# A change to a kernel

A Trainium2 kernel in raw Bass. Each change is traced through the code before it is run; then its result is given, and at the end why.

## The inputs

From the reference program:

~~~python
kernel_name = 'mk_decoder_postln_d1_seqx_r8_070c0b'
~~~

The reference program's inputs, by name, type and shape:

~~~text
x: float32 [4, 256, 128]
ctx_512: float32 [4, 64, 64]
L0_attn_key: float32 [4, 128, 128]
L0_attn_value: float32 [4, 128, 128]
L0_attn_time_maa_x: float32 [128]
L0_attn_time_maa_w: float32 [128]
L0_attn_time_maa_k: float32 [128]
L0_attn_time_maa_v: float32 [128]
L0_attn_time_maa_r: float32 [128]
L0_attn_time_maa_w1: float32 [128, 128]
L0_attn_time_maa_w2: float32 [4, 32, 128]
L0_attn_time_decay: float32 [128]
L0_attn_time_decay_w1: float32 [128, 64]
L0_attn_time_decay_w2: float32 [64, 128]
L0_attn_time_faaaa: float32 [2, 64]
L0_attn_W_r: float32 [128, 128]
L0_attn_W_k: float32 [128, 128]
L0_attn_W_v: float32 [128, 128]
L0_attn_W_o: float32 [128, 128]
L0_attn_ln_w: float32 [128]
L0_attn_ln_b: float32 [128]
L0_xattn_Wk: float32 [128, 128]
L0_xattn_bk: float32 [128]
L0_xattn_Wq: float32 [128, 128]
L0_xattn_bq: float32 [128]
L0_xattn_Wv: float32 [128, 128]
L0_xattn_bv: float32 [128]
L0_xattn_Wck: float32 [64, 128]
L0_xattn_bck: float32 [128]
L0_xattn_Wcq: float32 [128, 128]
L0_xattn_bcq: float32 [128]
L0_xattn_Wcv: float32 [64, 128]
L0_xattn_bcv: float32 [128]
L0_xattn_Wp: float32 [128, 128]
L0_xattn_bp: float32 [128]
L0_ffn_Wqkv: float32 [6, 128, 3072]
L0_ffn_q_scale: float32 [6, 64]
L0_ffn_k_scale: float32 [6, 64]
L0_ffn_Wo: float32 [6, 1024, 128]
L0_ffn_ln_g: float32 [6, 128]
L0_ffn_ln_b: float32 [6, 128]
L0_ffn_W1: float32 [6, 128, 682]
L0_ffn_b1: float32 [6, 682]
L0_ffn_W2: float32 [6, 341, 128]
L0_ffn_b2: float32 [6, 128]
~~~

## The kernel

This version passes the check below. Parts that the changes do not touch are left out, as marked.

~~~python
from contextlib import ExitStack
import concourse.bass as bass
from concourse import mybir
F32 = mybir.dt.float32
BF16 = mybir.dt.bfloat16
I32 = mybir.dt.int32
ALU = mybir.AluOpType
ACT = mybir.ActivationFunctionType
AX_X = mybir.AxisListType.X
P = 128
B, T = 4, 256
N = B * T
TILES = T // P
HALF = 512
# ... lines 15 to 17 left out
XH, XD, CTX, CC = 16, 8, 64, 64
XPAD = 32
HG = 4
DEPTH, LH, LD, WIN = 6, 16, 64, 32
PAIRS = LH // 2
SEG = WIN + P
INNER = 341
FC = [(0, 128), (128, 128), (256, 85)]
QK_SCALE = 8.0
# ... lines 27 to 31 left out
        def sb(name, shape, dt=F32):
            return ctx.enter_context(nc.sbuf_tensor(name, shape, dt))
        def sem(name):
            return ctx.enter_context(nc.semaphore(name))
        psum = ctx.enter_context(nc.psum_tensor("psum", [P, 8 * HALF], F32))
        ps = [psum[:, i * HALF:(i + 1) * HALF] for i in range(8)]
        g = {
            "sb": sb, "sem": sem, "ps": ps, "psum": psum, "t": t, "ctx": ctx,
            "ident": sb("identity", [P, P]), "identb": sb("identity_bf16", [P, P], BF16),
            "ones": sb("channel_mean", [P, P]), "blk": sb("head_mean", [P, P]), "eps": sb("epsilons", [P, 4]),
            "X": sb("X", [P, N]), "Z": sb("Z", [P, N]),
# ... lines 43 to 52 left out
def layer_norm(nc, g, name, src, dst, out=None):
    ps = g["ps"]
    with ExitStack() as scope:
        xc = scope.enter_context(nc.sbuf_tensor(f"{name}_xc", [P, N], F32))
        sq = scope.enter_context(nc.sbuf_tensor(f"{name}_sq", [P, N], F32))
# ... lines 58 to 60 left out
        col = [slice(c * HALF, (c + 1) * HALF) for c in range(2)]
# ... lines 62 to 95 left out
def time_mix(nc, g, scope):
    ps, t, sem = g["ps"], g["t"], g["sem"]
    def sb(name, shape, dt=F32):
        return scope.enter_context(nc.sbuf_tensor(f"tm_{name}", shape, dt))
    x = sb("x", [P, N])
    vec = sb("vec", [P, 9])
# ... lines 102 to 109 left out
    V = sb("V", [P, N])
# ... lines 111 to 116 left out
    S = sb("S", [P, 4 * HALF])
    SX = sb("SX", [P, 2 * HALF])
    Y = sb("Y", [P, N])
# ... lines 120 to 123 left out
    col = [slice(c * HALF, (c + 1) * HALF) for c in range(2)]
# ... lines 125 to 155 left out
    def _(dve):
# ... lines 157 to 185 left out
        for lv in range(1, LEVELS):
# ... lines 187 to 196 left out
            nc.vector.tensor_tensor(halves(suf)[:, :, 0, :], halves(suf)[:, :, 0, :],
                                    wv[:, :, 1:2].broadcast_to([P, n, mm]), ALU.mult).then_inc(s["suf"], 1)
            nc.vector.tensor_tensor(halves(pre)[:, :, 1, :], halves(pre)[:, :, 1, :],
                                    wv[:, :, 0:1].broadcast_to([P, n, mm]), ALU.mult).then_inc(s["pre"], 1)
            nxt = bp[1 + (lv - 1) % 2]
            nc.vector.tensor_tensor(nxt[:, :n].rearrange("p (n o) -> p n o", o=1), wv[:, :, 0:1], wv[:, :, 1:2],
                                    ALU.mult).then_inc(s["bpr"], 1)
# ... lines 204 to 206 left out
            nc.vector.tensor_tensor(rp[lv % 2][:, :, :], R2[:, :, :],
                                    pre[:, :].rearrange("p (o n) -> p o n", o=1).broadcast_to([P, RH, N]),
                                    ALU.mult).then_inc(s["rpr"], 1)
            select(lv - 1, lv - 1)
        select(LEVELS - 1, LEVELS - 1)
        for c in range(2):
            dve.wait_ge(s["yev"], c + 1)
            dve.wait_ge(s["mean"], c + 1)
            nc.vector.tensor_tensor(yc[:, col[c]], Y[:, col[c]], ps[c][:, :], ALU.subtract).then_inc(s["centred"], 1)
        for c in range(2):
            dve.wait_ge(s["centred"], c + 1)
            dve.wait_ge(s["rstd"], c + 1)
            nc.vector.tensor_tensor(yc[:, col[c]], yc[:, col[c]], sq[:, col[c]], ALU.mult).then_inc(s["yn"], 1)
            dve.wait_ge(s["yn"], c + 1)
            nc.vector.tensor_scalar(yc[:, col[c]], yc[:, col[c]], vec[:, 7:8], vec[:, 8:9], ALU.mult, ALU.add).then_inc(s["yna"], 1)
        for c in range(2):
            dve.wait_ge(s["ops"], c + 1)
            nc.vector.tensor_tensor(g["Z"][:, col[c]], x[:, col[c]], ps[4 + c][:, :], ALU.add)
    @block.scalar
    def _(act):
        for c in range(2):
            act.wait_ge(s["m1"], c + 1)
            nc.scalar.activation(m[:, col[c]], ps[c][:, :], ACT.Tanh).then_inc(s["mt"], 1)
        for c in range(2):
            act.wait_ge(s["lps"], c + 1)
            nc.scalar.activation(m[0:64, col[c]], ps[c][0:64, :], ACT.Tanh).then_inc(s["lev"], 1)
        for c in range(2):
            act.wait_ge(s["kps"], c + 1)
            nc.scalar.copy(K[:, col[c]], ps[2 + c][:, :]).then_inc(s["kev"], 1)
        for c in range(2):
            act.wait_ge(s["dps"], c + 1)
            nc.scalar.activation(w[:, col[c]], ps[c][:, :], ACT.Exp, bias=vec[:, 5:6]).then_inc(s["dev"], 1)
            act.wait_ge(s["dev"], c + 1)
            nc.scalar.activation(w[:, col[c]], w[:, col[c]], ACT.Exp, scale=-1.0).then_inc(s["wev"], 1)
        for c in range(2):
            act.wait_ge(s["vps"], c + 1)
            nc.scalar.copy(V[:, col[c]], ps[4 + c][:, :]).then_inc(s["vev"], 1)
        act.wait_ge(s["prep"], 1)
        for c in range(2):
            act.wait_ge(s["rps"], c + 1)
            for h in range(RH):
                r = slice(h * RD, (h + 1) * RD)
                nc.scalar.copy(R2[r, h, col[c]], ps[6 + c][r, :]).then_inc(s["rev"], 1)
        nc.scalar.preload_act_table_set(LN_EXP)
        act.wait_ge(s["gps"], LEVELS + 1)
        for c in range(2):
            nc.scalar.copy(SX[:, col[c]], ps[c][:, :]).then_inc(s["xev"], 1)
        for c in range(2):
            act.wait_ge(s["yps"], c + 1)
            nc.scalar.copy(Y[:, col[c]], ps[4 + c][:, :]).then_inc(s["yev"], 1)
        for c in range(2):
            act.wait_ge(s["centred"], c + 1)
            nc.scalar.activation(sq[:, col[c]], yc[:, col[c]], ACT.Square).then_inc(s["squared"], 1)
        for c in range(2):
            act.wait_ge(s["var"], c + 1)
            nc.scalar.activation(sq[:, col[c]], ps[2 + c][:, :], ACT.Ln, bias=g["eps"][:, 1:2]).then_inc(s["logvar"], 1)
        for c in range(2):
            act.wait_ge(s["logvar"], c + 1)
            nc.scalar.activation(sq[:, col[c]], sq[:, col[c]], ACT.Exp, scale=-0.5).then_inc(s["rstd"], 1)
    @block.tensor
    def _(pe):
        pe.wait_ge(s["in"], 64)
        pe.wait_ge(s["xxx"], 1)
        for c in range(2):
            nc.tensor.matmul(ps[c][:, :], W["w1"], yc[:, col[c]], start=True, stop=True).then_inc(s["m1"], 1)
        for f in range(4):
            for c in range(2):
                pe.wait_ge(s["mt"], c + 1 if f else 2)
                q = slice(32 * f, 32 * f + 32)
                nc.tensor.matmul(ps[2 * f + c][:, :], W["w2"][q, :], m[q, col[c]], start=True, stop=True).then_inc(s["m2"], 1)
        pe.wait_ge(s["addx"], 1)
        for c in range(2):
            nc.tensor.matmul(ps[c][0:64, :], dw1, mixed[:, 0, col[c]], start=True, stop=True).then_inc(s["lps"], 1)
        pe.wait_ge(s["addx"], 2)
        for c in range(2):
            nc.tensor.matmul(ps[2 + c][:, :], W["k"], mixed[:, 1, col[c]], start=True, stop=True).then_inc(s["kps"], 1)
        for c in range(2):
            pe.wait_ge(s["lev"], c + 1)
            nc.tensor.matmul(ps[c][:, :], dw2[:, :], m[0:64, col[c]], start=True, stop=True).then_inc(s["dps"], 1)
        pe.wait_ge(s["addx"], 3)
        for c in range(2):
# ... lines 288 to 290 left out
            o.then_inc(s["vps"], 1)
        pe.wait_ge(s["addx"], 4)
        for c in range(2):
            nc.tensor.matmul(ps[6 + c][:, :], W["r"], mixed[:, 3, col[c]], start=True, stop=True).then_inc(s["rps"], 1)
        def scores(step, kk, rr):
            for bi in range(B * TILES):
                tok = slice(bi * P, (bi + 1) * P)
                o = nc.tensor.matmul(ps[4 * (step % 2) + bi // 2][:, (bi % 2) * 2 * P:(bi % 2 + 1) * 2 * P],
                                     kk[:, tok], rr[:, :, tok], start=True, stop=True)
            o.then_inc(s["gps"], 1)
# ... lines 301 to 304 left out
        pe.wait_ge(s["vev"], 2)
# ... lines 306 to 316 left out
        for b in range(B):
# ... lines 318 to 322 left out
        for c in range(2):
            for b in (2 * c, 2 * c + 1):
                for h in range(RH):
                    r = slice(h * RD, (h + 1) * RD)
                    o0 = (b % 2) * T
                    vt = lambda i: V[:, (b * TILES + i) * P + h * RD:(b * TILES + i) * P + (h + 1) * RD]
                    st = lambda i: S[:, ((b * TILES + i) * RH + h) * P:((b * TILES + i) * RH + h + 1) * P]
                    nc.tensor.matmul(ps[4 + c][r, o0:o0 + P], vt(0), st(0), start=True, stop=True)
                    nc.tensor.matmul(ps[4 + c][r, o0 + P:o0 + T], vt(0), SX[:, (b * RH + h) * P:(b * RH + h + 1) * P], start=True, stop=False)
                    o = nc.tensor.matmul(ps[4 + c][r, o0 + P:o0 + T], vt(1), st(1), start=False, stop=True)
            o.then_inc(s["yps"], 1)
        for c in range(2):
            pe.wait_ge(s["yev"], c + 1)
            nc.tensor.matmul(ps[c][:, :], g["blk"][:, :], Y[:, col[c]], start=True, stop=True).then_inc(s["mean"], 1)
        for c in range(2):
            pe.wait_ge(s["squared"], c + 1)
            nc.tensor.matmul(ps[2 + c][:, :], g["blk"][:, :], sq[:, col[c]], start=True, stop=True).then_inc(s["var"], 1)
        for c in range(2):
            pe.wait_ge(s["yna"], c + 1)
            nc.tensor.matmul(ps[4 + c][:, :], W["o"], yc[:, col[c]], start=True, stop=True).then_inc(s["ops"], 1)
def cross_attention(nc, g, scope):
    ps, t, sem, X, Z = g["ps"], g["t"], g["sem"], g["X"], g["Z"]
    ident, identb = g["ident"], g["identb"]
    GROUPS = XH // HG
    VW = XH * XPAD
    SCALE = XD ** -0.5
    def sb(name, shape, dt=F32):
        return scope.enter_context(nc.sbuf_tensor(f"xa_{name}", shape, dt))
    wts = sb("wts", [P, 3 * P + VW + GROUPS * P])
    cw = sb("cw", [CC, P + VW])
    vec = sb("vec", [P, 5])
# ... lines 354 to 542 stand in the diff
    STEPS = DEPTH * B
    def sb(name, shape, dt=F32):
        return scope.enter_context(nc.sbuf_tensor(f"la_{name}", shape, dt))
    Wqkv = sb("Wqkv", [P, PAIRS, 3 * P])
    Wo = sb("Wo", [P, PAIRS, P])
    W1 = sb("W1", [P, 2 * INNER])
    W2 = sb("W2", [P, len(FC), P])
    vec = sb("vec", [P, 9])
    qks = sb("qks", [P, DEPTH, 2, 2 * LD])
    tc = sb("tc", [P, 2, TILES, 2 * P])
    tab = sb("tab", [P, DEPTH * 2 * HALF])
    mask = sb("mask", [P, TILES, 2 * SEG], BF16)
    xs = sb("xs", [P, T])
    V = sb("V", [P, 4, TILES, P])
    t1, t2, sq, qk = ([sb(f"{n}{i}", [P, HALF]) for i in range(2)] for n in ("t1", "t2", "sq", "qk"))
    ss, rn = ([sb(f"{n}{i}", [P, 8]) for i in range(2)] for n in ("ss", "rn"))
    qT = [sb(f"qT{i}", [P, T]) for i in range(2)]
    kz = [sb(f"kz{i}", [P, 2, T]) for i in range(2)]
    pr = [sb(f"pr{i}", [P, TILES * 2 * SEG]) for i in range(2)]
    mx, sm, rc = ([sb(f"{n}{i}", [P, 4]) for i in range(2)] for n in ("mx", "sm", "rc"))
    PT = [sb(f"PT{i}", [P, 2, T]) for i in range(2)]
    PW = [sb(f"PW{i}", [P, 2, WIN]) for i in range(2)]
    OT = sb("OT", [P, PAIRS, T])
    xf, xc, sqf = sb("xf", [P, T]), sb("xc", [P, T]), sb("sqf", [P, T])
    av, gt = sb("av", [P, len(FC), T]), sb("gt", [P, len(FC), T])
    per_pair = ["proj", "t1", "t2", "ss", "ssg", "sq", "vev", "ln", "rn", "rot", "qk", "tr", "tev", "sc", "max", "nmx", "exp",
                "rc", "pn", "pt", "ptev", "pwev", "pv", "otev"]
    per_step = ["xs", "wo", "x1", "xf", "mean", "xc", "sqf", "var", "lnv", "rstd", "xn", "xng", "hg", "av", "gb", "gelu", "hs", "w2", "x2"]
    s = {n: sem(f"la_{n}") for n in per_pair + per_step + ["in", "tabs", "zero", "x0", "wo_in", "ff_in"]}
    w_in = [sem(f"la_wqkv_in{p}") for p in range(PAIRS)]
    block = scope.enter_context(nc.Block())
    banks = g["psum"][:, 0:TILES * HALF].rearrange("p (t c) -> p t c", t=TILES)
    qk_banks, v_banks = banks[:, :, 0:2 * P], banks[:, :, 2 * P:3 * P]
    sc_banks = g["psum"][:, 3 * HALF:5 * HALF].rearrange("p (t c) -> p t c", t=TILES)[:, :, 0:2 * SEG] \
# ... lines 577 to 580 left out
    def run(eng, slot):
        for p in range(PAIRS):
            slot(0, p, lambda d: p >= d, False)
        with eng.Fori(1, STEPS) as j:
            for p in range(PAIRS):
                slot(j, p, lambda d: True, True)
        for p in range(PAIRS):
            slot(STEPS, p, lambda d: p < d, True)
    @block.sync
    def _(sp):
# ... lines 591 to 593 left out
        def load(layer, pair_wait, wo_wait, x2_wait):
# ... lines 595 to 605 left out
            sp.dma_start(vec[:, :], t["la_vec"][layer]).then_inc(s["ff_in"], 16)
# ... lines 607 to 610 left out
    def _(pe):
        pe.wait_ge(s["in"], 48)
        pe.wait_ge(s["zero"], 4)
        def slot(j, p, live, tail):
            k = PAIRS * j + p
            if live(0):
                if p == 0:
                    pe.wait_ge(s["xs"], 2 * j + 2)
                pe.wait_ge(w_in[p], 16 * (j // B) + 16)
                if live(1):
                    pe.wait_ge(s["t2"], k)
                    pe.wait_ge(s["vev"], k)
# ... lines 623 to 625 left out
            if tail and p == 3:
                pe.wait_ge(s["wo_in"], 16 * ((j - 1) // B) + 16)
# ... lines 628 to 631 left out
            if live(1):
                pe.wait_ge(s["qk"], k)
# ... lines 634 to 645 left out
            if live(3):
                pe.wait_ge(s["pn"], k - 2)
# ... lines 648 to 651 left out
                for h in range(2):
                    for i in range(TILES):
                        c0 = (2 * i + h) * SEG + WIN
# ... lines 655 to 657 left out
                o.then_inc(s["pt"], 1)
            if live(1):
                pe.wait_ge(s["tev"], 3 * k)
                if live(2):
                    pe.wait_ge(s["exp"], k - 1)
                qq, kk = qT[(p + 1) % 2], kz[(p + 1) % 2]
# ... lines 664 to 666 left out
                nc.tensor.matmul(seg(ps[4][:, 0:2 * SEG]), qq[:, P:T], kk[:, :, P - WIN:T], start=False, stop=True, skip_group_check=True).then_inc(s["sc"], 1)
            if tail and p == 7:
                pe.wait_ge(s["hs"], j)
# ... lines 670 to 672 left out
            if live(3):
# ... lines 674 to 676 left out
                for h in range(2):
                    r = slice(h * LD, (h + 1) * LD)
                    pt = PT[(p + 1) % 2]
# ... lines 680 to 682 left out
                o.then_inc(s["pv"], 1)
# ... lines 684 to 690 left out
        def hidden(j, c):
            f0, n = FC[c]
            if c == 0:
                pe.wait_ge(s["ff_in"], 48 * ((j - 1) // B) + 48)
# ... lines 695 to 701 left out
    def _(dve):
        nc.vector.tensor_copy(X[:, :], X0[:, :]).then_inc(s["x0"], 1)
        nc.vector.memset(kz[0][:, :, :], 0.0).then_inc(s["zero"], 1)
        nc.vector.memset(kz[1][:, :, :], 0.0).then_inc(s["zero"], 1)
        nc.vector.memset(PW[0][:, :, :], 0.0).then_inc(s["zero"], 1)
        nc.vector.memset(PW[1][:, :, :], 0.0).then_inc(s["zero"], 1)
        nc.vector.memset(gt[:, :, :], 0.0).then_inc(s["zero"], 1)
# ... lines 709 to 726 left out
        def slot(j, p, live, tail):
# ... lines 728 to 730 left out
            if tail and p == 4:
                dve.wait_ge(s["mean"], j)
                nc.vector.tensor_tensor(xc[:, :], xf[:, :], ps[6][:, 0:T], ALU.subtract).then_inc(s["xc"], 1)
# ... lines 734 to 737 left out
            if live(0):
                dve.wait_ge(s["proj"], k + 1)
                if live(2):
                    dve.wait_ge(s["qk"], k - 1)
                tiles = lambda x: x.rearrange("p (t c) -> p t c", t=TILES)
                nc.vector.tensor_tensor(tiles(t1[a][:, :]), qk_banks, tiles(tab[:, bass.ds(j // B * 2 * HALF, HALF)]), ALU.mult).then_inc(s["t1"], 1)
                nc.vector.tensor_tensor(tiles(t2[a][:, :]), qk_banks, tiles(tab[:, bass.ds(j // B * 2 * HALF + HALF, HALF)]), ALU.mult).then_inc(s["t2"], 1)
            if live(0) and p == PAIRS - 1:
                shift_in(xs, X, ((j + 1) % B) * T, s["xs"])
            if live(2):
                dve.wait_ge(s["exp"], k - 1)
                nc.vector.reciprocal(rc[a][:, :], sm[a][:, :]).then_inc(s["rc"], 1)
            if tail and p == 3:
                dve.wait_ge(s["wo"], j)
                nc.vector.tensor_tensor(X[:, bass.ds(off, T)], X[:, bass.ds(off, T)], ps[6][:, 0:T], ALU.add).then_inc(s["x1"], 1)
                dve.wait_ge(s["x1"], j)
                shift_in(xf, X, off, s["xf"])
            if live(3):
                dve.wait_ge(s["pt"], k - 2)
                if live(5):
                    dve.wait_ge(s["pv"], k - 4)
                nc.vector.tensor_copy(PT[(p + 1) % 2][:, :, :].rearrange("p h t -> p (h t)"), ps[5][:, :]).then_inc(s["ptev"], 1)
            if tail and p == 4:
                dve.wait_ge(s["rstd"], j)
                nc.vector.tensor_tensor(xc[:, :], xc[:, :], sqf[:, :], ALU.mult).then_inc(s["xn"], 1)
                dve.wait_ge(s["xn"], j)
                dve.wait_ge(s["ff_in"], 48 * ((j - 1) // B) + 48)
                nc.vector.tensor_scalar(xc[:, :], xc[:, :], vec[:, 7:8], vec[:, 8:9], ALU.mult, ALU.add).then_inc(s["xng"], 1)
            if tail and p == 5:
                values(j, 1)
            if live(0):
                dve.wait_ge(s["sq"], k + 1)
                nc.vector.tensor_reduce(ss[a][:, :], heads(sq[a][:, :]), AX_X, ALU.add).then_inc(s["ss"], 1)
                dve.wait_ge(s["ss"], k + 1)
                nc.vector.tensor_scalar(ss[a][:, :], ss[a][:, :], 1e-24, None, ALU.max).then_inc(s["ssg"], 1)
            if live(1):
                b = (p + 1) % 2
                dve.wait_ge(s["sc"], k)
                nc.vector.tensor_reduce(mx[b][:, :].rearrange("p (t h) -> p t h", t=TILES), sc_banks, AX_X, ALU.max).then_inc(s["max"], 1)
                dve.wait_ge(s["max"], k)
                nc.vector.tensor_scalar(mx[b][:, :], mx[b][:, :], -QK_SCALE, None, ALU.mult).then_inc(s["nmx"], 1)
            if tail and p == 7:
                dve.wait_ge(s["w2"], j)
                nc.vector.scalar_tensor_tensor(X[:, bass.ds(off, T)], ps[6][:, 0:T], vec[:, 6:7], X[:, bass.ds(off, T)],
                                               ALU.add, ALU.add).then_inc(s["x2"], 1)
        def values(j, c):
            n = FC[c][1]
            dve.wait_ge(s["hg"], 3 * (j - 1) + c + 1)
            nc.vector.tensor_scalar(av[0:n, c, :], ps[6][0:n, 0:T], vec[0:n, c:c + 1], None, ALU.add).then_inc(s["av"], 1)
# ... lines 787 to 790 left out
    def _(pool):
        def slot(j, p, live, tail):
            k = PAIRS * j + p
            a = p % 2
            if live(2):
                pool.wait_ge(s["rc"], k - 1)
                nc.gpsimd.tensor_tensor(seg(pr[a][:, :]), seg(pr[a][:, :]), bc(rc[a][:, :], SEG), ALU.mult).then_inc(s["pn"], 1)
            if tail and p == 7:
                pool.wait_ge(s["gelu"], j)
                pool.wait_ge(s["av"], 3 * j)
                nc.gpsimd.tensor_tensor(av[:, :, :], av[:, :, :], gt[:, :, :], ALU.mult).then_inc(s["hs"], 1)
            if live(0):
                pool.wait_ge(s["t2"], k + 1)
                half = lambda x: x[:, :].rearrange("p (h u d) -> p h u d", u=2, d=LD // 2)
                nc.gpsimd.tensor_tensor(half(t1[a]), half(t1[a]), half(t2[a])[:, :, ::-1, :], ALU.add).then_inc(s["rot"], 1)
                pool.wait_ge(s["rot"], k + 1)
                pool.wait_ge(s["rn"], k + 1)
                if live(2):
                    pool.wait_ge(s["tr"], k - 1)
                nc.gpsimd.tensor_tensor(heads(qk[a][:, :]), heads(t1[a][:, :]), bc(rn[a][:, :], LD), ALU.mult).then_inc(s["qk"], 1)
        run(pool, slot)
    @block.scalar
    def _(act):
        act.wait_ge(s["zero"], 6)
        def slot(j, p, live, tail):
            k = PAIRS * j + p
            a = p % 2
            if live(2):
                act.wait_ge(s["nmx"], k - 1)
                if live(4):
                    act.wait_ge(s["pt"], k - 3)
                for i in range(TILES):
                    for h in range(2):
                        n = 2 * i + h
                        o = nc.scalar.activation(pr[a][:, n * SEG:(n + 1) * SEG], ps[3 + i][:, h * SEG:(h + 1) * SEG], ACT.Exp,
                                                 scale=QK_SCALE, bias=mx[a][:, n:n + 1], accum_out=sm[a][:, n:n + 1])
                o.then_inc(s["exp"], 1)
# ... lines 828 to 834 left out
            if live(1):
# ... lines 836 to 839 left out
                nc.scalar.copy(qT[b][:, :], ps[2][:, 0:T]).then_inc(s["tev"], 1)
                for h in range(2):
                    r = slice(h * LD, (h + 1) * LD)
                    nc.scalar.copy(kz[b][r, h, :], ps[2][r, T:]).then_inc(s["tev"], 1)
            if tail and p == 4:
                act.wait_ge(s["var"], j)
                nc.scalar.activation(sqf[:, :], ps[6][:, 0:T], ACT.Ln, bias=eps[:, 0:1]).then_inc(s["lnv"], 1)
                act.wait_ge(s["lnv"], j)
                nc.scalar.activation(sqf[:, :], sqf[:, :], ACT.Exp, scale=-0.5).then_inc(s["rstd"], 1)
            if live(0):
# ... lines 850 to 852 left out
                nc.scalar.activation(sq[a][:, :].rearrange("p (t c) -> p t c", t=TILES), qk_banks, ACT.Square).then_inc(s["sq"], 1)
                if live(4):
                    act.wait_ge(s["pv"], k - 3)
                nc.scalar.copy(V[:, p % 4, :, :], v_banks).then_inc(s["vev"], 1)
            if live(3):
                act.wait_ge(s["pt"], k - 2)
                if live(5):
                    act.wait_ge(s["pv"], k - 4)
                nc.scalar.copy(PW[(p + 1) % 2][96:P, :, :], ps[7][96:P, T:].rearrange("p (h q) -> p h q", h=2)[:, :, 0:WIN]).then_inc(s["pwev"], 1)
            if tail and p == 5:
                gates(j, 1)
            if live(0):
                act.wait_ge(s["ssg"], k + 1)
                nc.scalar.activation(rn[a][:, :], ss[a][:, :], ACT.Ln, scale=SS_SCALE).then_inc(s["ln"], 1)
                act.wait_ge(s["ln"], k + 1)
                nc.scalar.activation(rn[a][:, :], rn[a][:, :], ACT.Exp, scale=-0.5, bias=eps[:, 2:3]).then_inc(s["rn"], 1)
            if tail and p == 6:
                act.wait_ge(s["gb"], 3 * j)
                nc.scalar.activation(gt[:, :, :], gt[:, :, :], ACT.Gelu).then_inc(s["gelu"], 1)
                nc.scalar.preload_act_table_set(LN_EXP)
            if live(3):
                act.wait_ge(s["pv"], k - 2)
                if tail and p == 3:
                    act.wait_ge(s["wo"], j)
                nc.scalar.copy(OT[:, (p - 3) % PAIRS, :], ps[7][:, 0:T]).then_inc(s["otev"], 1)
        def gates(j, c):
            n = FC[c][1]
            act.wait_ge(s["av"], 3 * (j - 1) + c + 1)
            nc.scalar.activation(gt[0:n, c, :], ps[6][0:n, T:2 * T], ACT.Identity, bias=vec[0:n, 3 + c:4 + c]).then_inc(s["gb"], 1)
        run(act, slot)
def _constants():
    import numpy as np
    bf16 = lambda a: (np.ascontiguousarray(a, np.float32).view(np.uint32) >> 16).astype(np.uint16)
    i = np.arange(P)
    c = {"ident": np.eye(P, dtype=np.float32), "identb": bf16(np.eye(P)),
         "ones": np.full((P, P), 1.0 / P, np.float32),
         "blk": np.where(i[:, None] // RD == i[None, :] // RD, 1.0 / RD, 0.0).astype(np.float32)}
    eps = np.zeros((P, 4), np.float32)
    eps[:, 0], eps[:, 1], eps[:, 2] = LN_EPS, GN_EPS, 0.5 * np.log(SS_SCALE)
    c["eps"] = eps
    m = np.zeros((P, LEVELS, P), np.int32)
    src, tgt = i[:, None], i[None, :]
    m[:, 0] = src == tgt
    for lv in range(LEVELS - 1):
        h = 1 << lv
        m[:, lv + 1] = (src // (2 * h) == tgt // (2 * h)) & (src % (2 * h) < h) & (tgt % (2 * h) >= h)
# ... lines 899 to 908 stand in the diff
    for tile in range(TILES):
        mask[:, tile] = np.where(near & (k + tile * P >= 0), 0.0, -BIG)[:, None, :]
    c["la_mask"] = bf16(mask.reshape(P, TILES, 2 * SEG))
    half = np.arange(0, LD, 2, dtype=np.float64)
    pos = np.arange(T, dtype=np.float64)
    freqs = (pos[:, None] * (1.0 / 10000.0 ** (half / LD))[None, :])
    scale = ((half + 0.4 * LD) / (1.4 * LD))[None, :] ** ((pos - T // 2) / (WIN // 2))[:, None]
    tc = np.zeros((2, T, 2, 2, 2, LD // 2))
    for n, sc in enumerate((scale, 1.0 / scale)):
        tc[0, :, n] = (np.cos(freqs) * sc)[:, None, None, :]
        tc[1, :, n, :, 0] = (np.sin(freqs) * sc)[:, None, :]
        tc[1, :, n, :, 1] = -(np.sin(freqs) * sc)[:, None, :]
    c["la_tc"] = tc.reshape(2, TILES, P, 2 * P).transpose(2, 0, 1, 3).astype(np.float32)
    return c
def _layout(a):
    import numpy as np
    f = lambda n: np.asarray(a[n])
    cols = lambda *names: np.stack([f(n).reshape(P) for n in names], 1)
    d = {"xT": f("x").reshape(N, P).T}
    tm = "L0_attn_"
    d["tm_vec"] = cols(*(tm + n for n in ("time_maa_x", "time_maa_w", "time_maa_k", "time_maa_v", "time_maa_r", "time_decay",
                                          "time_faaaa", "ln_w", "ln_b")))
    d["tm_w"] = np.concatenate([f(tm + "time_maa_w1"), f(tm + "time_maa_w2").reshape(P, P), f(tm + "W_r"), f(tm + "W_k"),
                                f(tm + "W_v"), f(tm + "W_o"), f(tm + "time_decay_w1")], 1)
    d["tm_dw2"] = f(tm + "time_decay_w2")
    xa = "L0_xattn_"
    def padded(w):
        out = np.zeros((w.shape[0], XH, XPAD), np.float32)
        out[:, :, :XD] = w.reshape(-1, XH, XD)
        return out.reshape(-1, XH * XPAD)
    wp = padded(f(xa + "Wp").T).T.reshape(XH // HG, P, P).transpose(1, 0, 2).reshape(P, -1)
    d["xa_w"] = np.concatenate([f(xa + "Wq"), f(xa + "Wk"), f(xa + "Wcq"), padded(f(xa + "Wv")), wp], 1)
    d["xa_cw"] = np.concatenate([f(xa + "Wck"), padded(f(xa + "Wcv"))], 1)
    d["xa_vec"] = cols(*(xa + n for n in ("bq", "bk", "bcq", "bck", "bp")))
    d["xa_vb"] = np.broadcast_to(np.stack([padded(f(xa + n)[None])[0] for n in ("bv", "bcv")]), (P, 2, XH * XPAD))
# ... lines 944 to 952 left out
    vec = np.zeros((DEPTH, 9, P), np.float32)
# ... lines 954 to 958 left out
    qk = np.stack([f(la + "q_scale"), f(la + "k_scale")], 1)
# ... lines 960 to 974 left out
~~~

## The check

Each version is built for the chip and then run in the instruction-level simulator with its race detector on. The run must end, and the outputs must be finite and agree with the reference within bounds. A version can fail by a data race, a semaphore race, a deadlock, NaN or inf, wrong values, a read of memory that it has not written, or a refusal by the build. The simulator fills memory that was never written with NaN and refuses most reads of bytes that still belong to an earlier tile.

## Change 1, to the kernel above

~~~diff
--- before.py
+++ after.py
@@ -354,189 +354,260 @@
     vb = sb("vb", [P, 2, VW])
     ctxT = sb("ctxT", [CC, B * P])
     hm = sb("hm", [P, XH])
-    causal = sb("causal", [P, 2, 2 * T], BF16)
+    causal = sb("causal", [P, HG * P], BF16)
     xb = sb("xb", [P, T])
     cb = sb("cb", [CC, P])
-    qT, kT, qcT, kcT = (sb(n, [P, T]) for n in ("qT", "kT", "qcT", "kcT"))
-    kz = sb("kz", [P, XH, T])
-    kcz = sb("kcz", [P, XH, CTX])
-    V = sb("V", [P, TILES, VW])
-    Vc = sb("Vc", [P, XH // 2, 2 * XPAD])
-    Pb = [sb(f"Pb{i}", [P, 4 * HALF]) for i in range(2)]
+    qT, kT, qcT = (sb(n, [P, T]) for n in ("qT", "kT", "qcT"))
+    kcT = sb("kcT", [P, B * CTX])
+    kz = [sb(f"kz{i}", [P, HG, T]) for i in range(2)]
+    kcz = [sb(f"kcz{i}", [P, HG, CTX]) for i in range(2)]
+    V = sb("V", [P, GROUPS, TILES, P])
+    Vc = sb("Vc", [P, GROUPS, 2, 2 * XPAD])
+    Pb = [sb(f"Pb{i}", [P, 4 * HALF]) for i in range(GROUPS)]
     PT = [sb(f"PT{i}", [P, 2 * HALF]) for i in range(2)]
-    mx, sm, rc = (sb(n, [P, 2, 16]) for n in ("mx", "sm", "rc"))
+    mx, sm, rc = (sb(n, [P, GROUPS, 16]) for n in ("mx", "sm", "rc"))
     Y = sb("Y", [P, GROUPS, T])
     Wq, Wk, Wcq = (wts[:, i * P:(i + 1) * P] for i in range(3))
     Wv = wts[:, 3 * P:3 * P + VW]
     Wp = wts[:, 3 * P + VW:].rearrange("p (g c) -> p g c", g=GROUPS)
-    def parts(a):
-        return [(a[:, 0:2 * HALF].rearrange("p (h k) -> p h k", k=T), 0, 4, T),
-                (a[:, 2 * HALF:3 * HALF].rearrange("p (h k) -> p h k", k=P), 4, 8, P),
-                (a[:, 3 * HALF:4 * HALF].rearrange("p (h k) -> p h k", k=CTX), 8, 16, CTX)]
-    def psum_parts():
-        r = lambda b, k: ps[b][:, :].rearrange("p (h k) -> p h k", k=k)
-        return [(r(0, T), 0, 2, T), (r(1, T), 2, 4, T), (r(2, P), 4, 8, P), (r(3, CTX), 8, 16, CTX)]
-    def sbuf_parts(a):
-        r = lambda b, k: a[:, b * HALF:(b + 1) * HALF].rearrange("p (h k) -> p h k", k=k)
-        return [r(0, T), r(1, T), r(2, P), r(3, CTX)]
-    col = lambda a, i, lo, hi, n: a[:, i, lo:hi].rearrange("p (h o) -> p h o", o=1).broadcast_to([P, hi - lo, n])
-    names = ["in", "zero", "xb", "qps", "kps", "qcps", "kcps", "vps", "vcps", "qev", "kev", "qcev", "kcev", "kz", "kcz", "vev", "vcev",
-             "sps", "max", "sub", "exp", "sum", "rc", "pn", "tps", "pev", "yps", "yev", "wps", "res"]
+    BANKS = [(0, 2, T), (2, 4, T), (4, 8, P), (8, 16, CTX)]
+    rows = lambda a, n: a.rearrange("p (h k) -> p h k", k=n)
+    bank_of = lambda a, i: a[:, i * HALF:(i + 1) * HALF]
+    names = ["in", "zero", "xb", "kps", "qps", "qcps", "kcps", "kev", "qev", "qcev", "kcev", "kz", "vps", "vev",
+             "sps", "max", "nmx", "exp", "rc", "pn", "tps", "pev", "pv", "yev", "wps", "res"]
     s = {n: sem(f"xa_{n}") for n in names}
     block = scope.enter_context(nc.Block())
+    def run(slot):
+        def over(eng):
+            for u in range(GROUPS):
+                slot(0, u, lambda d: u >= d, False)
+            with eng.Fori(1, B) as b:
+                for u in range(GROUPS):
+                    slot(b, u, lambda d: True, True)
+            for u in range(3):
+                slot(B, u, lambda d: u < d, True)
+        return over
     @block.sync
     def _(sp):
         for dst, src in ((wts[:, :], "xa_w"), (cw[:, :], "xa_cw"), (vec[:, :], "xa_vec"), (vb[:, :, :], "xa_vb"),
-                         (ctxT[:, :], "ctxT"), (hm[:, :], "xa_hm"), (causal[:, :, :], "xa_causal")):
+                         (ctxT[:, :], "ctxT"), (hm[:, :], "xa_hm"), (causal[:, :], "xa_causal")):
             sp.dma_start(dst, t[src]).then_inc(s["in"], 16)
     NIN = 7 * 16
     @block.tensor
     def _(pe):
         pe.wait_ge(s["in"], NIN)
-        def scores(b, u):
-            hs = slice(HG * u, HG * u + HG)
-            if u:
-                pe.wait_ge(s["sub"], GROUPS * b + u)
-            for i in range(2):
-                nc.tensor.matmul(ps[i][:, :], identb[:, :], causal[:, 1, :], start=True, stop=False)
-                nc.tensor.matmul(ps[i][:, :], qT[:, P:T], kz[:, HG * u + 2 * i:HG * u + 2 * i + 2, :], start=False, stop=True)
-            nc.tensor.matmul(ps[2][:, :], identb[:, :], causal[:, 0, :], start=True, stop=False)
-            nc.tensor.matmul(ps[2][:, :], qT[:, 0:P], kz[:, hs, 0:P], start=False, stop=True)
-            for i in range(TILES):
-                o = nc.tensor.matmul(ps[3][:, i * T:(i + 1) * T], qcT[:, i * P:(i + 1) * P], kcz[:, hs, :], start=True, stop=True)
-            o.then_inc(s["sps"], 1)
-        with pe.Fori(0, B) as b:
-            pe.wait_ge(s["xb"], 2 * b + 2)
-            nc.tensor.matmul(ps[1][:, 0:T], Wk, xb[:, :], start=True, stop=True).then_inc(s["kps"], 1)
-            nc.tensor.matmul(ps[0][:, 0:T], Wq, xb[:, :], start=True, stop=True).then_inc(s["qps"], 1)
-            nc.tensor.matmul(ps[3][:, 0:CTX], cw[:, 0:P], cb[:, 0:CTX], start=True, stop=True).then_inc(s["kcps"], 1)
-            nc.tensor.matmul(ps[2][:, 0:T], Wcq, xb[:, :], start=True, stop=True).then_inc(s["qcps"], 1)
-            for i in range(TILES):
-                nc.tensor.matmul(ps[4 + i][:, :], xb[:, i * P:(i + 1) * P], Wv, start=True, stop=True).then_inc(s["vps"], 1)
-            nc.tensor.matmul(ps[6][:, :], cb[:, :], cw[:, P:], start=True, stop=True).then_inc(s["vcps"], 1)
-            pe.wait_ge(s["kz"], 16 * b + 16)
-            pe.wait_ge(s["kcz"], b + 1)
-            pe.wait_ge(s["qev"], b + 1)
-            pe.wait_ge(s["qcev"], b + 1)
-            scores(b, 0)
-            for u in range(GROUPS):
-                if u + 1 < GROUPS:
-                    scores(b, u + 1)
-                p = Pb[u % 2]
-                pe.wait_ge(s["pn"], 3 * GROUPS * b + 3 * (u + 1))
-                for i in range(2):
-                    if u or i:
-                        pe.wait_ge(s["pev"], 2 * (2 * GROUPS * b + 2 * u + i))
-                    else:
-                        pe.wait_ge(s["vev"], 2 * b + 2)
-                    for h in range(2):
-                        hh = 2 * i + h
-                        q1 = hh * T
-                        q0 = 2 * HALF + hh * P
-                        nc.tensor.transpose(ps[4][:, h * T:h * T + P], p[:, q0:q0 + P], ident[:, :])
-                        nc.tensor.transpose(ps[4][:, h * T + P:(h + 1) * T], p[:, q1:q1 + P], ident[:, :])
-                        nc.tensor.transpose(ps[5][:, h * P:(h + 1) * P], p[:, q1 + P:q1 + T], ident[:, :])
-                    for q in range(TILES):
-                        c0 = 3 * HALF + q * T + i * P
-                        o = nc.tensor.transpose(ps[5][:, T + q * P:T + (q + 1) * P], p[:, c0:c0 + P], ident[:, :])
-                    o.then_inc(s["tps"], 1)
-                    pe.wait_ge(s["pev"], 2 * (2 * GROUPS * b + 2 * u + i + 1))
-                    if i == 0:
-                        if u:
-                            pe.wait_ge(s["yev"], GROUPS * b + u)
-                        else:
-                            pe.wait_ge(s["vcev"], 2 * b + 2)
-                    pt = PT[i]
-                    for h in range(2):
-                        hh = 2 * i + h
-                        v = slice((HG * u + hh) * XPAD, (HG * u + hh + 1) * XPAD)
-                        r = slice(XPAD * hh, XPAD * hh + XPAD)
-                        nc.tensor.matmul(ps[6][r, 0:T], V[:, 0, v], pt[:, h * T:(h + 1) * T], start=True, stop=False, skip_group_check=True)
-                        nc.tensor.matmul(ps[6][r, P:T], V[:, 1, v], pt[:, HALF + h * P:HALF + (h + 1) * P], start=False, stop=False, skip_group_check=True)
-                    o = nc.tensor.matmul(ps[6][64 * i:64 * i + 64, 0:T], Vc[:, 2 * u + i, :], pt[:, HALF + T:], start=False, stop=True, skip_group_check=True)
-                o.then_inc(s["yps"], 1)
-            pe.wait_ge(s["yev"], GROUPS * b + GROUPS)
-            for u in range(GROUPS):
-                o = nc.tensor.matmul(ps[7][:, 0:T], Wp[:, u, :], Y[:, u, :], start=(u == 0), stop=(u == GROUPS - 1))
-            o.then_inc(s["wps"], 1)
+        nc.tensor.matmul(ps[6][:, 0:B * CTX], cw[:, 0:P], ctxT[:, :].rearrange("c (b r k) -> c b r k", b=B, r=2)[:, :, 0, :],
+                         start=True, stop=True).then_inc(s["kcps"], 1)
+        pe.wait_ge(s["kcev"], 1)
+        def slot(b, u, live, tail):
+            g = GROUPS * b + u
+            qk = lambda i: scores(g, u, i, live)
+            if live(0) and u == 0:
+                if live(1):
+                    pe.wait_ge(s["vev"], 3 * g)
+                nc.tensor.matmul(ps[7][:, 0:T], Wk, X[:, bass.ds(b * T, T)], start=True, stop=True).then_inc(s["kps"], 1)
+                nc.tensor.matmul(ps[7][:, T:2 * T], Wq, X[:, bass.ds(b * T, T)], start=True, stop=True).then_inc(s["qps"], 1)
+            if live(2) and u == 0:
+                turned(g, u, 0)
+            if live(0):
+                if u == 0:
+                    pe.wait_ge(s["qev"], b + 1)
+                pe.wait_ge(s["kz"], g + 1)
+                qk(0)
+            if live(2) and u != 0:
+                turned(g, u, 0)
+            if live(0):
+                qk(1)
+                qk(2)
+                if u == 0:
+                    if live(3):
+                        pe.wait_ge(s["yev"], g - 2)
+                    nc.tensor.matmul(ps[6][:, 0:T], Wcq, X[:, bass.ds(b * T, T)], start=True, stop=True).then_inc(s["qcps"], 1)
+            if live(2):
+                turned(g, u, 1)
+            if live(0) and u == 0:
+                pe.wait_ge(s["qcev"], b + 1)
+            if live(2):
+                weighted(g, u, 0, live)
+            if live(0):
+                qk(3)
+                if u == 0:
+                    pe.wait_ge(s["xb"], 2 * b + 2)
+                else:
+                    pe.wait_ge(s["vev"], 3 * g)
+                    if tail and u == 3:
+                        pe.wait_ge(s["res"], b)
+                c = slice(u * P, (u + 1) * P)
+                for i in range(TILES):
+                    nc.tensor.matmul(ps[7][:, i * P:(i + 1) * P], xb[:, i * P:(i + 1) * P], Wv[:, c], start=True, stop=True)
+                nc.tensor.matmul(ps[7][:, 2 * P:3 * P], cb[:, :], cw[:, P + u * P:2 * P + u * P], start=True, stop=True).then_inc(s["vps"], 1)
+            if live(2):
+                weighted(g, u, 1, live)
+            if tail and u == 2:
+                pe.wait_ge(s["yev"], GROUPS * b)
+                pe.wait_ge(s["vev"], (3 * g + 3) if live(0) else 3 * GROUPS * B)
+                for n in range(GROUPS):
+                    o = nc.tensor.matmul(ps[7][:, 0:T], Wp[:, n, :], Y[:, n, :], start=(n == 0), stop=(n == GROUPS - 1))
+                o.then_inc(s["wps"], 1)
+        def scores(g, u, i, live):
+            if live(1):
+                pe.wait_ge(s["exp"], 4 * (g - 1) + i + 1)
+            kk, kc = kz[u % 2], kcz[u % 2]
+            if i < 2:
+                nc.tensor.matmul(ps[i][:, :], qT[:, P:T], kk[:, 2 * i:2 * i + 2, :], start=True, stop=False, skip_group_check=True)
+                nc.tensor.matmul(rows(ps[i][:, :], T)[:, :, P:T], identb[:, :], causal[:, 0:2 * P], start=False, stop=True,
+                                 skip_group_check=True).then_inc(s["sps"], 1)
+            elif i == 2:
+                nc.tensor.matmul(ps[2][:, :], qT[:, 0:P], kk[:, :, 0:P], start=True, stop=False)
+                nc.tensor.matmul(ps[2][:, :], identb[:, :], causal[:, :], start=False, stop=True).then_inc(s["sps"], 1)
+            else:
+                for q in range(TILES):
+                    o = nc.tensor.matmul(ps[3][:, q * T:(q + 1) * T], qcT[:, q * P:(q + 1) * P], kc[:, :, :], start=True, stop=True)
+                o.then_inc(s["sps"], 1)
+        def turned(g, u, i):
+            p = Pb[(u - 2) % GROUPS]
+            n = g - 2
+            pe.wait_ge(s["pn"], 4 * n + 4)
+            if i:
+                pe.wait_ge(s["pev"], 2 * (2 * n + 1))
+            for h in range(2):
+                hh = 2 * i + h
+                q1 = hh * T
+                q0 = 2 * HALF + hh * P
+                nc.tensor.transpose(ps[4][:, h * T:h * T + P], p[:, q0:q0 + P], ident[:, :])
+                nc.tensor.transpose(ps[4][:, h * T + P:(h + 1) * T], p[:, q1:q1 + P], ident[:, :])
+                nc.tensor.transpose(ps[5][:, h * P:(h + 1) * P], p[:, q1 + P:q1 + T], ident[:, :])
+            for q in range(TILES):
+                c0 = 3 * HALF + q * T + i * P
+                o = nc.tensor.transpose(ps[5][:, T + q * P:T + (q + 1) * P], p[:, c0:c0 + P], ident[:, :])
+            o.then_inc(s["tps"], 1)
+        def weighted(g, u, i, live):
+            n = g - 2
+            un = (u - 2) % GROUPS
+            pe.wait_ge(s["pev"], 2 * (2 * n + i + 1))
+            if i == 0:
+                pe.wait_ge(s["vev"], 3 * n + 3)
+                if live(3):
+                    pe.wait_ge(s["yev"], n)
+            pt = PT[i]
+            for h in range(2):
+                hh = 2 * i + h
+                v = slice(hh * XPAD, (hh + 1) * XPAD)
+                nc.tensor.matmul(ps[6][v, 0:T], V[:, un, 0, v], pt[:, h * T:(h + 1) * T], start=True, stop=False, skip_group_check=True)
+                nc.tensor.matmul(ps[6][v, P:T], V[:, un, 1, v], pt[:, HALF + h * P:HALF + (h + 1) * P], start=False, stop=False, skip_group_check=True)
+            nc.tensor.matmul(ps[6][64 * i:64 * i + 64, 0:T], Vc[:, un, i, :], pt[:, HALF + T:], start=False, stop=True,
+                             skip_group_check=True).then_inc(s["pv"], 1)
+        run(slot)(pe)
     @block.vector
     def _(dve):
-        nc.vector.memset(Vc[:, :, :], 0.0).then_inc(s["zero"], 1)
+        nc.vector.memset(Vc[:, :, :, :], 0.0).then_inc(s["zero"], 1)
         dve.wait_ge(s["in"], NIN)
         dve.wait_ge(s["zero"], 1)
-        with dve.Fori(0, B) as b:
-            nc.vector.tensor_copy(xb[:, :], X[:, bass.ds(b * T, T)]).then_inc(s["xb"], 1)
-            nc.vector.tensor_copy(cb[:, :], ctxT[:, bass.ds(b * P, P)]).then_inc(s["xb"], 1)
-            dve.wait_ge(s["kev"], b + 1)
-            for h in range(XH):
-                nc.vector.tensor_scalar(kz[:, h, :], kT[:, :], hm[:, h:h + 1], None, ALU.mult).then_inc(s["kz"], 1)
-            dve.wait_ge(s["kcev"], b + 1)
-            nc.vector.tensor_tensor(kcz[:, :, :], kcT[:, 0:CTX].rearrange("p (o k) -> p o k", o=1).broadcast_to([P, XH, CTX]),
-                                    hm[:, :].rearrange("p (h o) -> p h o", o=1).broadcast_to([P, XH, CTX]), ALU.mult).then_inc(s["kcz"], 1)
-            for i in range(TILES):
-                dve.wait_ge(s["vps"], 2 * b + i + 1)
-                nc.vector.tensor_tensor(V[:, i, :], ps[4 + i][:, :], vb[:, 0, :], ALU.add).then_inc(s["vev"], 1)
-            dve.wait_ge(s["vcps"], b + 1)
-            for h in range(2):
-                r = slice(64 * h, 64 * h + 64)
-                pair = lambda a: a.rearrange("p (n h d) -> p n h d", h=2, d=XPAD)[:, :, h, :]
-                nc.vector.tensor_tensor(Vc[r, :, h * XPAD:(h + 1) * XPAD], pair(ps[6][r, :]), pair(vb[r, 1, :]), ALU.add).then_inc(s["vcev"], 1)
-            def shifted(u):
-                dve.wait_ge(s["sps"], GROUPS * b + u + 1)
-                for a, lo, hi, n in psum_parts():
-                    nc.vector.tensor_reduce(mx[:, u % 2, lo:hi], a, AX_X, ALU.max).then_inc(s["max"], 1)
-                dve.wait_ge(s["max"], 4 * GROUPS * b + 4 * (u + 1))
-                if u >= 2:
-                    dve.wait_ge(s["tps"], 2 * GROUPS * b + 2 * (u - 1))
-                for (a, lo, hi, n), d in zip(psum_parts(), sbuf_parts(Pb[u % 2])):
-                    i = nc.vector.tensor_tensor(d, a, col(mx, u % 2, lo, hi, n), ALU.subtract)
-                i.then_inc(s["sub"], 1)
-            shifted(0)
-            for u in range(GROUPS):
+        dve.wait_ge(s["kcev"], 1)
+        def slot(b, u, live, tail):
+            g = GROUPS * b + u
+            if live(0) and u == 0:
+                nc.vector.tensor_scalar(xb[:, :], X[:, bass.ds(b * T, T)], 1.0, None, ALU.mult).then_inc(s["xb"], 1)
+                nc.vector.tensor_scalar(cb[:, :], ctxT[:, bass.ds(b * P, P)], 1.0, None, ALU.mult).then_inc(s["xb"], 1)
+                dve.wait_ge(s["kev"], b + 1)
+                keys(b, g, 0)
+            if live(0):
+                maxima(g, u, 0)
+            if live(1):
+                dve.wait_ge(s["exp"], 4 * g)
+                nc.vector.reciprocal(rc[:, (u - 1) % GROUPS, :], sm[:, (u - 1) % GROUPS, :]).then_inc(s["rc"], 1)
+            if live(2):
+                turned(g, 0, live)
+            if live(0):
+                maxima(g, u, 1)
+                maxima(g, u, 2)
+            if live(2):
+                turned(g, 1, live)
+            if live(0):
                 if u + 1 < GROUPS:
-                    shifted(u + 1)
-                dve.wait_ge(s["exp"], GROUPS * b + u + 1)
-                for a, lo, hi, n in parts(Pb[u % 2]):
-                    nc.vector.tensor_reduce(sm[:, u % 2, lo:hi], a, AX_X, ALU.add).then_inc(s["sum"], 1)
-                dve.wait_ge(s["sum"], 3 * GROUPS * b + 3 * (u + 1))
-                nc.vector.reciprocal(rc[:, u % 2, :], sm[:, u % 2, :]).then_inc(s["rc"], 1)
-            dve.wait_ge(s["wps"], b + 1)
-            nc.vector.scalar_tensor_tensor(Z[:, bass.ds(b * T, T)], ps[7][:, 0:T], vec[:, 4:5], X[:, bass.ds(b * T, T)],
-                                           ALU.add, ALU.add).then_inc(s["res"], 1)
+                    keys(b, g + 1, u + 1)
+                maxima(g, u, 3)
+                dve.wait_ge(s["vps"], g + 1)
+                c = slice(u * P, (u + 1) * P)
+                nc.vector.tensor_tensor(V[:, u, :, :], ps[7][:, 0:2 * P].rearrange("p (t c) -> p t c", t=TILES),
+                                        vb[:, 0:1, c].broadcast_to([P, TILES, P]), ALU.add).then_inc(s["vev"], 1)
+                for h in range(2):
+                    r = slice(64 * h, 64 * h + 64)
+                    pair = lambda a: a.rearrange("p (n h d) -> p n h d", h=2, d=XPAD)[:, :, h, :]
+                    nc.vector.tensor_tensor(Vc[r, u, :, h * XPAD:(h + 1) * XPAD], pair(ps[7][r, 2 * P:3 * P]), pair(vb[r, 1, c]),
+                                            ALU.add).then_inc(s["vev"], 1)
+            if tail and u == 2:
+                o = (b - 1) * T
+                dve.wait_ge(s["wps"], b)
+                nc.vector.scalar_tensor_tensor(Z[:, bass.ds(o, T)], ps[7][:, 0:T], vec[:, 4:5], X[:, bass.ds(o, T)],
+                                               ALU.add, ALU.add).then_inc(s["res"], 1)
+        def keys(b, g, u):
+            for h in range(HG):
+                nc.vector.tensor_scalar(kz[u % 2][:, h, :], kT[:, :], hm[:, HG * u + h:HG * u + h + 1], None, ALU.mult)
+            nc.vector.tensor_tensor(kcz[u % 2][:, :, :], kcT[:, bass.ds(b * CTX, CTX)].rearrange("p (o k) -> p o k", o=1).broadcast_to([P, HG, CTX]),
+                                    hm[:, HG * u:HG * u + HG].rearrange("p (h o) -> p h o", o=1).broadcast_to([P, HG, CTX]),
+                                    ALU.mult).then_inc(s["kz"], 1)
+        def maxima(g, u, i):
+            lo, hi, n = BANKS[i]
+            dve.wait_ge(s["sps"], 4 * g + i + 1)
+            nc.vector.tensor_reduce(mx[:, u, lo:hi], rows(ps[i][:, :], n), AX_X, ALU.max).then_inc(s["max"], 1)
+            dve.wait_ge(s["max"], 4 * g + i + 1)
+            nc.vector.tensor_scalar(mx[:, u, lo:hi], mx[:, u, lo:hi], -SCALE, None, ALU.mult).then_inc(s["nmx"], 1)
+        def turned(g, i, live):
+            n = g - 2
+            dve.wait_ge(s["tps"], 2 * n + i + 1)
+            if live(3):
+                dve.wait_ge(s["pv"], 2 * (n - 1) + i + 1)
+            for c in range(2):
+                nc.vector.tensor_copy(PT[i][:, c * HALF:(c + 1) * HALF], ps[4 + c][:, :]).then_inc(s["pev"], 1)
+        run(slot)(dve)
     @block.gpsimd
     def _(pool):
-        with pool.Fori(0, B) as b:
-            for u in range(GROUPS):
-                pool.wait_ge(s["rc"], GROUPS * b + u + 1)
-                for a, lo, hi, n in parts(Pb[u % 2]):
-                    nc.gpsimd.tensor_tensor(a, a, col(rc, u % 2, lo, hi, n), ALU.mult).then_inc(s["pn"], 1)
+        def slot(b, u, live, tail):
+            if live(1):
+                g = GROUPS * b + u
+                un = (u - 1) % GROUPS
+                pool.wait_ge(s["rc"], g)
+                for i, (lo, hi, n) in enumerate(BANKS):
+                    a = rows(bank_of(Pb[un], i), n)
+                    r = rc[:, un, lo:hi].rearrange("p (h o) -> p h o", o=1).broadcast_to([P, hi - lo, n])
+                    nc.gpsimd.tensor_tensor(a, a, r, ALU.mult).then_inc(s["pn"], 1)
+        run(slot)(pool)
     @block.scalar
     def _(act):
         act.wait_ge(s["in"], NIN)
-        with act.Fori(0, B) as b:
-            act.wait_ge(s["kps"], b + 1)
-            nc.scalar.activation(kT[:, :], ps[1][:, 0:T], ACT.Identity, bias=vec[:, 1:2]).then_inc(s["kev"], 1)
-            act.wait_ge(s["kcps"], b + 1)
-            nc.scalar.activation(kcT[:, 0:CTX], ps[3][:, 0:CTX], ACT.Identity, bias=vec[:, 3:4]).then_inc(s["kcev"], 1)
-            act.wait_ge(s["qps"], b + 1)
-            nc.scalar.activation(qT[:, :], ps[0][:, 0:T], ACT.Identity, bias=vec[:, 0:1]).then_inc(s["qev"], 1)
-            act.wait_ge(s["qcps"], b + 1)
-            nc.scalar.activation(qcT[:, :], ps[2][:, 0:T], ACT.Identity, bias=vec[:, 2:3]).then_inc(s["qcev"], 1)
-            def exps(u):
-                act.wait_ge(s["sub"], GROUPS * b + u + 1)
-                nc.scalar.activation(Pb[u % 2][:, :], Pb[u % 2][:, :], ACT.Exp, scale=SCALE).then_inc(s["exp"], 1)
-            exps(0)
-            for u in range(GROUPS):
-                if u + 1 < GROUPS:
-                    exps(u + 1)
-                for i in range(2):
-                    act.wait_ge(s["tps"], 2 * GROUPS * b + 2 * u + i + 1)
-                    if u:
-                        act.wait_ge(s["yps"], GROUPS * b + u)
-                    for c in range(2):
-                        nc.scalar.copy(PT[i][:, c * HALF:(c + 1) * HALF], ps[4 + c][:, :]).then_inc(s["pev"], 1)
-                act.wait_ge(s["yps"], GROUPS * b + u + 1)
-                nc.scalar.copy(Y[:, u, :], ps[6][:, 0:T]).then_inc(s["yev"], 1)
+        act.wait_ge(s["kcps"], 1)
+        nc.scalar.activation(kcT[:, :], ps[6][:, 0:B * CTX], ACT.Identity, bias=vec[:, 3:4]).then_inc(s["kcev"], 1)
+        def slot(b, u, live, tail):
+            g = GROUPS * b + u
+            if live(0) and u == 0:
+                act.wait_ge(s["kps"], b + 1)
+                nc.scalar.activation(kT[:, :], ps[7][:, 0:T], ACT.Identity, bias=vec[:, 1:2]).then_inc(s["kev"], 1)
+                act.wait_ge(s["qps"], b + 1)
+                nc.scalar.activation(qT[:, :], ps[7][:, T:2 * T], ACT.Identity, bias=vec[:, 0:1]).then_inc(s["qev"], 1)
+            if live(3):
+                act.wait_ge(s["pv"], 2 * (g - 2))
+                if tail and u == 3:
+                    act.wait_ge(s["wps"], b)
+                nc.scalar.copy(Y[:, (u - 3) % GROUPS, :], ps[6][:, 0:T]).then_inc(s["yev"], 1)
+            if live(0):
+                if tail:
+                    act.wait_ge(s["tps"], 2 * (g - 3))
+                exps(g, u, 0)
+                exps(g, u, 1)
+                if u == 0:
+                    act.wait_ge(s["qcps"], b + 1)
+                    nc.scalar.activation(qcT[:, :], ps[6][:, 0:T], ACT.Identity, bias=vec[:, 2:3]).then_inc(s["qcev"], 1)
+                exps(g, u, 2)
+                exps(g, u, 3)
+        def exps(g, u, i):
+            lo, hi, n = BANKS[i]
+            act.wait_ge(s["nmx"], 4 * g + i + 1)
+            for r in range(hi - lo):
+                o = nc.scalar.activation(Pb[u][:, i * HALF + r * n:i * HALF + (r + 1) * n], ps[i][:, r * n:(r + 1) * n], ACT.Exp,
+                                         scale=SCALE, bias=mx[:, u, lo + r:lo + r + 1], accum_out=sm[:, u, lo + r:lo + r + 1])
+            o.then_inc(s["exp"], 1)
+        run(slot)(act)
 def local_layers(nc, g, scope):
     ps, t, sem, X, X0 = g["ps"], g["t"], g["sem"], g["Z"], g["X"]
     ident, identb, eps = g["ident"], g["identb"], g["eps"]
@@ -899,10 +970,7 @@
     c["tm_masks"] = m
     c["xa_hm"] = (i[:, None] // XD == np.arange(XH)[None, :]).astype(np.float32)
     cut = np.where(i[None, :] > i[:, None], -BIG, 0.0)
-    causal = np.zeros((P, 2, 2 * T))
-    causal[:, 0] = np.tile(cut, (1, 4))
-    causal[:, 1] = np.tile(np.concatenate([np.zeros((P, P)), cut], 1), (1, 2))
-    c["xa_causal"] = bf16(causal)
+    c["xa_causal"] = bf16(np.tile(cut, (1, HG)))
     q, k = i[:, None], np.arange(SEG)[None, :] - WIN
     near = (k <= q) & (q - k <= WIN)
     mask = np.zeros((P, TILES, 2, SEG))
~~~

### Trace

1. The diff, hunk by hunk.
- Buffers: `causal` becomes [128, 512] bf16, `kcT` [128, 256], `kz`/`kcz` two buffers of four heads, `V`, `Vc`, `Pb`, `mx`, `sm`, `rc` four deep.
- `run`: prologue, `Fori(1, B)`, three epilogue slots; g = 4b + u.
- PE: scores in banks 0 to 3, transposes in 4 and 5, bank 6 for kc, qc and `weighted`, bank 7 for k, q, V and `Wp`.
- DVE takes over the `PT` copies and negates the maxima. ACT runs Exp from PSUM with `accum_out`. Pool scales `Pb[un]`.
- Constant `xa_causal` becomes `cut` tiled four times, [128, 512], matching the tile.

2. Counts per group: `sps`, `max`, `nmx`, `exp`, `pn` 4; `vev` 3; `tps`, `pv` 2; `pev` 4; `kz`, `vps`, `rc`, `yev` 1. Prologue `live(d)` is u ≥ d, epilogue is u < d. Groups 0 to 15 are scored; the last `turned` is slot 17 (n = 15), the last `Y` copy slot 18.

3. Can slot 0 run? PE: kcps, waits `kcev` 1, writes k and q, waits `qev` 1 and `kz` 1. DVE runs `keys(0, 0, 0)` after `kev` 1. ACT gives `qcev` after `exps` 0 and 1, which need `sps` 1 and 2, already issued. `qk(3)` follows. No cycle here.

4. Bank 7 at u == 0. PE issues the k matmul into `ps[7][:, 0:T]` with `kps`, and directly behind it the q matmul into `ps[7][:, T:2 * T]` with `qps`. ACT runs `act.wait_ge(s["kps"], b + 1)` and then reads `ps[7][:, 0:T]` into `kT`. Does anything hold that read until the q matmul is complete, or hold the q matmul until the read is complete? `kps` reaches 1 at the end of the first matmul only. The wait on `qps` stands after the `kT` activation. PE has no wait between the two matmuls. Columns 0:256 and 256:512 of fp32 are bytes 0 to 1023 and 1024 to 2047 of one 2 KiB bank, on all 128 partitions. The Trainium skill, page "PSUM — Partial Sum Buffer", states that a TensorE write and a ScalarE read on one bank and quadrant collide even at disjoint columns, and that PSUM is to be guarded by bank, not by address. The old code put k in `ps[1]` and q in `ps[0]`. This pair is unordered from b = 0, slot 0, and again at slots 4, 8 and 12: a PSUM bank conflict.

5. Bank 7, other users. V matmuls at u == 0 follow `qev` b+1, which ACT raises after reading q, the `kT` read issued ahead of it. At u ≠ 0 they wait `vev` 3g. `Wp` at slot 6 waits `vev` 21, the three evacuations of group 6. Slot 7 waits `res` 1. The k matmul at slot 4 waits `vev` 12. At slot 18 `Wp` waits 48 = 3·16. These are ordered.

6. Bank 6. The qc matmul at slot 4 waits `yev` 2, the copy of group 1 made in ACT slot 4 after `pv` 4. `weighted(4, 0, 0)` follows `qcev` 2. For u ≠ 0, `weighted` waits `yev` n, the copy of group n−1. At slot 2 (`live(3)` false) the last reader was `qcT`, waited in slot 0. ACT reads only after both `pv` of the group. The zero regions: each `start=True` matmul covers one quadrant of 32 partitions, and the Vc matmul adds on 64 partitions whose columns 0:256 are all set. Nothing open in this bank.

7. Banks 4 and 5. `turned(g, u, 1)` waits `pev` 4n+2, the copies of half 0. `turned(g, u, 0)` has no `pev` wait; does it overwrite half 1 of group n−1 early? The previous slot ran `weighted(.., 1)`, whose wait is `pev` 2(2(n−1)+2) = 4n, earlier in PE's stream. That wait covers it. DVE's write of `PT[i]` waits `pv` 2(n−1)+i+1, the last reader.

8. Banks 0 to 3. `scores` waits `exp` 4(g−1)+i+1, ACT's read of the same bank for group g−1, which itself followed `nmx` and so DVE's reduce. ACT reads bank i after `nmx` 4g+i+1, so DVE and ACT never share a bank. The mask matmul adds on columns set by the preceding `start=True` write; `cut` lands on keys 128:256 for query tile 1 and on keys 0:128 for tile 0, as before.

9. `qT`, `kT`, `qcT` reuse at slot 4. ACT overwrites them after `kps`/`qps` 2; those matmuls complete after slot 3's score matmuls, since the Trainium skill, page "PSUM — Partial Sum Buffer", says matmuls complete in program order. DVE's last `kT` read, `keys(0, 3, 3)`, gave `kz` 4, which PE waited in slot 3. Ordered.

10. `kz[u % 2]`. `keys(b, g+1, u+1)` in slot g overwrites the buffer of group g−1 after `sps` 4g+3, later than all of g−1's matmuls. At u == 0, `kz[0]` held group g−2, and slot g−1 waited `sps` beyond it. The single `kz` increment sits on the last of five instructions on DVE's in-order queue.

11. `xb`, `V`, `Pb`, `Y`. `xb` at slot 4 follows DVE's wait `vps` 4. `V[:, u]` at slot g follows `vps` g+1, after `weighted` of g−4 in slot g−2. `Pb[u]` at slot 4 waits `tps` 2, both transposes of group 0. `Y[:, 0]` at slot 7 waits `wps` 1; `Wp` waits `yev` 4. `sm[:, u]` rewrite follows `nmx` of group g, raised on DVE after the reciprocal of g−4. `rc` rewrite in slot g follows `exp` 4g, which came after `tps` and so `pn` of g−5. All held.

12. Steady state, slot 5. DVE `maxima(0)` needs `sps` 21, issued first by PE. PE `turned(0)` needs `pn` 16, from `rc` 4 in DVE slot 4. `qk(1)` needs `exp` 18 from ACT slot 4. ACT slot 5 opens on `pv` 6, from PE slot 4. At slot 4, PE's `yev` 2 needs `pv` 4 from slot 3. Every wait points backward; no deadlock found.

13. Operands. PE now takes `X[:, bass.ds(b * T, T)]` as moving operand at a register offset inside `Fori`; the Trainium skill does not say whether that is allowed, so it stays a build risk. `ctxT` slice r = 0 takes columns b·128 to b·128+63, the former `cb[:, 0:CTX]`. Space: `Pb` grows 16 KiB, `kz` and `kcz` shrink 10 KiB. Whether `accum_out` starts from zero per instruction is not shown in the printed lines.

14. Weighing. Step 4 leaves an ACT read of bank 7 unordered against the q matmul into the same bank, in the first slot, with no wait covering it on any schedule. The bytes are disjoint, so detection rests on tracking by bank, which the check names. The register-offset PE operand would be met earlier but is only possible. The forecast is a data race on bank 7.

Verdict before the run: it fails with a data race (chance of passing: 27 in 100).

### Result

The version failed with a data race.

~~~text
PsumBankConflict: PSUM bank conflict (core 0): Activation READ(psum) and the earlier PE WRITE(psum) both use PSUM bank 7, partitions 0-31, and nothing orders them: the earlier instruction is PE instruction #131 and engine Activation is only synchronized with PE instructions through #130.
Prior Instruction I-570 :  PE Matmult out=[dt.float32@psum_set+3840:[[4096, 128], [1, 256]]] in=[dt.float32@X_set:[[1024, 128], [1, 256]], dt.float32@xa_wts_set:[[1408, 128], [1, 128]]] start_tensor_calc=True stop_tensor_calc=True tile_size=(128, 128) tile_position=(0, 0)  update:S[xa_qps]++1
Current Instruction I-1608 : ACT Activation wait:S[xa_kps]>=1 out=[dt.float32@xa_kT_set:[[256, 128], [1, 256]]] in=[dt.float32@psum_set+3584:[[4096, 128], [1, 256]], dt.float32@xa_vec_set+1:[[5, 128], [1, 1]], 1, 0] func=ActivationFunctionType.Identity  update:S[xa_kev]++1
~~~

## Trying a fix

Step 4 found this fault: the Activation READ at psum offset 3584 waits only for `kps` (PE #130) and fills `kT`, while PE #131, raising `qps`, writes offset 3840 of the same bank 7. The repair must put the `qps` wait ahead of the `kT` read.

~~~diff
--- before.py
+++ after.py
@@ -583,6 +583,6 @@
             if live(0) and u == 0:
                 act.wait_ge(s["kps"], b + 1)
+                act.wait_ge(s["qps"], b + 1)
                 nc.scalar.activation(kT[:, :], ps[7][:, 0:T], ACT.Identity, bias=vec[:, 1:2]).then_inc(s["kev"], 1)
-                act.wait_ge(s["qps"], b + 1)
                 nc.scalar.activation(qT[:, :], ps[7][:, T:2 * T], ACT.Identity, bias=vec[:, 0:1]).then_inc(s["qev"], 1)
             if live(3):
~~~

ACT now reads bank 7 only after both projections are complete, in slots 0, 4, 8 and 12. PE issues k and q back to back without waiting for `kev`, so the earlier wait adds no cycle. The V matmuls still follow `qev`. No count or space changes. The remaining risk is a fault further on that the early stop hid, such as bank 6 reuse or the epilogue counts; recounting them shows none. Chance of passing: 85 in 100.

The patched version passed the check.

The run confirms that the `qps` wait ahead of the `kT` read orders bank 7; the patched version was not run on a chip. The patch cures the fault. It gives up only the overlap of the `kT` read with the q matmul, which the bank rule forbids. The `kps` wait is now redundant, since `qps` comes from the later matmul. The try says that the repair must put the `qps` wait first, but that is not the only repair: a PE wait for `kev` at b + 1 before the q matmul would order the same pair the other way round.

## Why change 1 failed

The Trainium skill, page "PSUM — Partial Sum Buffer", gives the rule: two engines must not access one bank and quadrant at once, even at different columns. The earlier kernel kept k in `ps[1]` and q in `ps[0]`, so separate banks protected the read. A chip would be harmed where the two accesses overlap in time: the page reports error 1004 and mostly wrong data for the colliding reader (not run for this kernel).

The trace in hindsight. Step 4 decided it, and it holds. One clause of step 14 is false: it says that the check names tracking by bank, but the check lists a data race and says nothing of banks.

The result settles step 14's doubt: for these two engines' accesses in PSUM the checker goes by bank, and reports the pair although the bytes are disjoint. Step 13 left two points open, the operand `X[:, bass.ds(b * T, T)]` on PE and the start value of `accum_out`. The patched version keeps both, so the build accepts the operand and the simulated values agree; neither is settled for the chip. Step 7 did not cover n = 0, where the earlier users of banks 4 and 5 stand in parts of the kernel that are not all printed. The trace named no second fault, and the patched version showed none.

To carry over. When a change packs two matmul outputs into one PSUM bank, check that each ScalarE or VectorE access to that bank is ordered, before or after, against every matmul that writes the same bank and quadrant, not only against the one that produced its own columns. Either side may do the waiting.
